# A change to a kernel

A Trainium2 kernel in raw Bass for eight cores. Each change is traced through the code before it is run; then its result is given, and at the end why.

## The inputs

From the reference program:

~~~python
kernel_name = 'mk_decoder_postln_d1_seqx_r8_95b9ea'
~~~

The reference program's inputs, by name, type and shape, before any split over the cores:

~~~text
x: float32 [16, 56, 256]
ctx_2048: float32 [16, 1500, 256]
mask_BxS2_ik0: int32 [16, 1500]
L0_attn_Wq: float32 [256, 256]
L0_attn_bq: float32 [256]
L0_attn_Wk: float32 [256, 128]
L0_attn_bk: float32 [128]
L0_attn_Wv: float32 [256, 128]
L0_attn_bv: float32 [128]
L0_attn_Wo: float32 [256, 256]
L0_attn_bo: float32 [256]
L0_attn_Wr: float32 [256, 16]
L0_attn_br: float32 [16]
L0_xattn_Wq: float32 [256, 256]
L0_xattn_bq: float32 [256]
L0_xattn_Wk: float32 [256, 256]
L0_xattn_bk: float32 [256]
L0_xattn_Wv: float32 [256, 256]
L0_xattn_bv: float32 [256]
L0_xattn_Wo: float32 [256, 256]
L0_xattn_bo: float32 [256]
L0_xattn_ln_gamma: float32 [256]
L0_xattn_ln_beta: float32 [256]
L0_xattn_residual_scale: float32 []
L0_ffn_weight_up: float32 [1024, 256]
L0_ffn_weight_down: float32 [256, 1024]
L0_ffn_norm_weight: float32 [256]
L0_ffn_gamma: float32 [256]
~~~

## The kernel

This version passes the check below. Parts that the changes do not touch are left out, as marked.

~~~python
from contextlib import ExitStack
import numpy as np
import concourse.bass as bass
from concourse import mybir
F32 = mybir.dt.float32
F32R = mybir.dt.float32r
BF16 = mybir.dt.bfloat16
I32 = mybir.dt.int32
ALU = mybir.AluOpType
ACT = mybir.ActivationFunctionType
AX = mybir.AxisListType
CORES = 8
BATCH, SEQ, D = 16, 56, 256
B = BATCH // CORES
CTX = 1500
NH, HD = 16, 16
NKV = 8
HID = 1024
SLOT = 64
KD = D // 128
HB = HID // 128
HG = 4
HN = HID // HG
CT = 125
NT = CTX // CT
NCH = 3
CH = CTX // NCH
TPC = NT // NCH
CHUNKS = B * NCH
PIECES = 2 + TPC
QUAD = 4 * SEQ
PAIR = 2 * SEQ
HQ = 2 * QUAD
RING = 4
PR = 5
CR = 3
CS = 4
WP = 4
FIRST = 4
TURN_AT, SCORE_AT, PROBS_AT = 8, 12, 19
EXP_AT = 14
LATE = 6
BETWEEN = 3
MAGNITUDE_TILES = (0, 0, 0, 1, 1, 2, 2, 3)
SUMS_AT = 4
TERNARY_TILES = (6, 7, 8, 10, 11, 12, 14, 16)
FINISH_TILES = (17, 19)
WARM_FIRST, WARM_OUT, WARM_NORM = 8, 3, 23
SCALE = float(HD) ** -0.5
CLIP = 50.0
EXP_MAX = float(np.exp(np.float64(CLIP)))
EXP_MIN = float(np.exp(np.float64(-CLIP)))
NEG = -1e30
MAGIC = 1.5 * 2.0 ** 23
QB = 127.0
R_BQK, R_BO1, R_EARLY = 0, 384, 640
R_BO2, R_LNG, R_LNB, R_NW, R_FG, R_LATE = 0, 256, 512, 768, 1024, 1280
K_ID, K_D8, K_D4, K_D2, K_DJ, K_DH, K_COS, K_SIN = 0, 128, 136, 140, 142, 144, 160, 176
C_BV1, C_BQ2, C_BK2, C_BV2, C_BR, C_RS = 192, 194, 196, 198, 200, 201
C_HALF = 202
K_ALL = 204
W_QK, W_V, W_R, W_FIRST = 0, 384, 512, 544
def spread(ap, axis, n):
    ap = ap.unsqueeze(axis)
    shape = list(ap.shape)
    shape[axis] = n
    return ap.to_broadcast(shape)
def build(nc, x, xT, ctx_in, mask, w_first, w_o, w_q2, w_k2, w_v2, w_o2, w_up, w_down,
          rows_early, rows_late, consts, out):
    with ExitStack() as ctx:
        def sb(name, shape, dt=F32):
            return ctx.enter_context(nc.sbuf_tensor(name, shape, dt))
        def sem(name):
            return ctx.enter_context(nc.semaphore(name))
        SC = ctx.enter_context(nc.psum_tensor("SC", [128, 2, 2, 512], F32))
        A = [ctx.enter_context(nc.psum_tensor(f"A{i}", [128, 512], F32)) for i in range(2)]
        W = [ctx.enter_context(nc.psum_tensor(f"W{i}", [128, 512], F32)) for i in range(2)]
        ring = [W[0], W[1], A[0], A[1]]
        S = [SC[:, i // 2, i % 2, :] for i in range(4)]
        kc = sb("kc", [128, K_ALL])
        ident = kc[:, K_ID:K_ID + 128]
        d8 = kc[:, K_D8:K_D8 + 8]
        d4 = kc[:, K_D4:K_D4 + 4]
        dj = kc[:, K_DJ:K_DJ + 2]
        dh = kc[0:SLOT, K_DH:K_DH + 16]
        rl = sb("rl", [128, R_LATE])
        sgam, lng_rs = (rl[:, r:r + D] for r in (R_FG, R_LNG))
        ones = sb("ones", [128, 128])
        warm_w = sb("warm_w", [128, 128], BF16)
        ones_b = sb("ones_b", [128, SLOT], BF16)
        half = sb("half", [128, 1])
        neg_half = sb("neg_half", [128, 1])
        neg_magic = sb("neg_magic", [128, 1])
        wo2 = sb("wo2", [128, KD, D])
        wk = [sb(f"wk_{s}", [128, KD, D], F32R) for s in ("hi", "lo")]
# ... lines 96 to 99 left out
        wdn = sb("wdn", [128, HB, D], F32R)
        wsum = sb("wsum", [128, 2, WP])
        wscale = sb("wscale", [128, 2])
        wpos = sb("wpos", [128, 2])
        wneg = sb("wneg", [128, 2])
        nbr = sb("nbr", [128, 1])
        rs = sb("rs", [128, 1])
        rs2 = sb("rs2", [128, 1])
        mski = sb("mski", [CT, B * NT], I32)
        mscale = sb("mscale", [CT, B * NT])
        mbias = sb("mbias", [CT, B * NT])
# ... lines 111 to 117 left out
        kst = [sb(f"kst{b}", [128, KD, CTX]) for b in range(B)]
        v2 = [sb(f"v2_{b}", [128, NT, NH // 2, 4, HD]) for b in range(B)]
        wk_raw, wv_raw = (sb(f"w{c}_raw", [128, KD * D])[:, :] for c in "kv")
        with ExitStack() as lent:
            def early(name, shape, dt=F32):
                return lent.enter_context(nc.sbuf_tensor(name, shape, dt))
# ... lines 124 to 143 left out
            m8 = early("m8", [SLOT, 8])
            negm = early("negm", [SLOT, SEQ], BF16)
            drop = early("drop", [SLOT, NH, SEQ], BF16)
            st_max = early("st_max", [128, NH])
            st_sum = early("st_sum", [128, NH])
            st_rec = early("st_rec", [128, NH])
            stats1 = early("stats1", [128, 6])
            mv1 = early("mv1", [128, 2])
            eps1 = early("eps1", [128, 1])
            rstd1 = early("rstd1", [128, 1])
        pe4 = pe[:, :].rearrange("p (g j k) -> p g j k", g=NKV, j=2)[:, :, :, 0:SEQ]
        pe3 = pe[:, :].rearrange("p (h k) -> p h k", k=SLOT)[:, :, 0:SEQ]
        qbd = [sb(f"qbd{b}", [128, KD, 4, SEQ]) for b in range(B)]
        P = [sb(f"P{i}", [CT, 2 * HQ]) for i in range(PR)]
        swapped = sb("swapped", [128, KD, SEQ])
        rec = sb("rec", [128, KD, SEQ])
        num = sb("num", [128, KD, SEQ])
        small = sb("small", [128, 36])
        stats2, mv2, stats3, mv3, stats4, mv4 = (
            small[:, o:o + n] for o, n in ((0, 6), (6, 2), (8, 6), (14, 2), (16, 6), (22, 2)))
        eps, eps3, rstd, rstd3, root, scale3 = (small[:, 24 + i:25 + i] for i in range(6))
        umax, least, unit, quant, s5 = (small[:, 30 + i:31 + i] for i in range(5))
        rows = craw[:, 0, :, :].rearrange("p k n -> p (k n)")
        dl, x2 = (rows[:, D * i:D * i + D] for i in range(2))
        rows_2 = craw[:, 1, :, :].rearrange("p k n -> p (k n)")
# ... lines 169 to 201 left out
        w_means = sem("w_means")
# ... lines 203 to 250 left out
        k_ready = sem("k_ready")
        v_ready = sem("v_ready")
        qbd_ready = sem("qbd_ready")
        s2_ready = sem("s2_ready")
        p2_exp = sem("p2_exp")
# ... lines 256 to 275 left out
        hTlo_ready = sem("hTlo_ready")
        dn_ready = sem("dn_ready")
        y3_steps = sem("y3_steps")
        y3_ready = sem("y3_ready")
        VALUES = range(2, PIECES)
        ORDER = [(n, r) for n in (0, 1) for r in VALUES] + [(0, 0)] + [(n, r) for n in (2, 3) for r in VALUES]
        ORDER += [(0, 1)] + [(n, r) for n in (1, 2, 3) for r in range(2)]
        BEFORE = len(ORDER)
        ORDER += [(4, r) for r in VALUES] + [(4, 0), (4, 1), (5, 2), (5, 3), (5, 4), (5, 5), (5, 0), (5, 1)]
        RINGS = [i % RING for i in range(BEFORE + LATE)]
        RINGS += [(3, 0, 1)[i % 3] for i in range(len(ORDER) - len(RINGS))]
        def column(p):
            r, h, i = p // 4, p // 2 % 2, p % 2
            return 4 * h + 2 * r + i
        def between(t):
            first = BEFORE + LATE + 2 * t
            return first, min(first + 2, len(ORDER))
        def bank_of(i):
            return ring[RINGS[i]]
        def last_piece(ring_bank, end):
            return max((j for j in range(end) if RINGS[j] == ring_bank), default=None)
        def k_count(i):
            return sum(r < 2 for _, r in ORDER[:i + 1])
        def v_count(i):
            return sum(r >= 2 for _, r in ORDER[:i + 1])
        def hT_group(part, g):
            n = HB // HG
            return hT[part][:, n * g:n * g + n, :].rearrange("p k n -> p (k n)")
        def steps_with(t, tiles):
            return [step for step, tile in enumerate(tiles) if tile == t]
        def ternary_part(i, part):
            n = KD * HID // WP
            return (up_raw, down_raw)[i], slice(n * part, n * part + n)
        def at(n, r):
            return ORDER.index((n, r))
        def chunk_end(n):
            return max(at(n, r) for r in range(PIECES)) + 1
        block = ctx.enter_context(nc.Block())
        @block.sync
        def _(sp):
            def chunk(n):
                if n >= CR:
                    sp.wait_ge(clo_ready, n - CR + 1)
                sp.dma_start(craw[:, n % CR, :, :], ctx_in[n, :, :, :]).then_inc(c_in[n % CR], 16)
# ... lines 320 to 324 left out
            sp.dma_start(w1[:, :, W_V:W_FIRST], w_first[:, :, W_V:W_FIRST]).then_inc(w1_rest_in, 16)
            sp.dma_start(kc[:, :], consts).then_inc(const_in, 16)
            sp.dma_start(re[:, :], rows_early.partition_broadcast(128)).then_inc(re_in, 16)
            sp.dma_start(wk_raw, w_k2).then_inc(wk_in, 16)
# ... lines 329 to 344 left out
        def _(te):
# ... lines 346 to 424 left out
            products = ((0, 0), (1, 0), (0, 1))
            def bank_free(ring_bank, end=len(ORDER)):
                before = last_piece(ring_bank, end)
                if before is not None:
                    if ORDER[before][1] < 2:
                        te.wait_ge(k_ready, k_count(before))
                    else:
                        te.wait_ge(v_ready, v_count(before))
            def product(i, s):
# ... lines 434 to 436 left out
                if s == 0:
                    te.wait_ge(chi_ready, n + 1)
                if n == 0 and r in (0, 2) and s < 2:
                    te.wait_ge((whi_ready, wlo_ready)[s], 2 - r // 2)
                if ci == 1:
                    te.wait_ge(clo_ready, n + 1)
                c = (chi, clo)[ci]
                for k in range(KD):
                    first, last = s == 0 and k == 0, s == 2 and k == KD - 1
                    if r < 2:
                        mm = te.matmul(bank[:, 0:CH], wk[wi][:, k, 128 * r:128 * r + 128],
                                       c[:, n % CS, k, :], start=first, stop=last)
                    else:
                        mm = te.matmul(bank[0:CT, 0:D], c[:, n % CS, k, CT * (r - 2):CT * (r - 1)],
                                       wv[wi][:, k, :], start=first, stop=last)
                if s == 2:
                    mm.then_inc(piece_ready, 1)
            def piece(i):
                bank_free(RINGS[i], i)
                for s in range(3):
                    product(i, s)
            def pieces(first, last):
                for i in range(first, last):
                    piece(i)
            def scores(t):
                b, i = divmod(t, NT)
                if i % TPC == 0:
                    te.wait_ge(k_ready, max(k_count(at(b * NCH + i // TPC, r)) for r in range(2)))
                if t >= 2:
                    te.wait_ge(p2_exp, t - 1)
                if i == 0:
                    te.wait_ge(qbd_ready, b + 1)
                for r in range(KD):
                    for h in range(2):
                        rows_h = slice(64 * h, 64 * h + 64)
                        mm = te.matmul(SC[0:CT, t % 2, h, QUAD * r:QUAD * r + QUAD],
                                       kst[b][rows_h, r, CT * i:CT * i + CT], qbd[b][rows_h, r, :, :],
                                       start=r == 0, stop=r == KD - 1)
                mm.then_inc(s2_ready, 1)
            def weigh(t):
                b, i = divmod(t, NT)
                te.wait_ge(p2_clip, t + 1)
                if i == 0:
                    te.wait_ge(set_den, b + 1)
                    bank_free(RING - B + b)
                if i % TPC == 0:
                    te.wait_ge(v_ready, max(v_count(at(b * NCH + i // TPC, r)) for r in range(2, PIECES)))
                for k in range(KD):
                    for e in range(2):
                        for g in range(4):
                            p = 4 * k + g
                            c = PAIR * column(p) + SEQ * e
                            mm = te.matmul(A[b][32 * g:32 * g + 32, SEQ * (2 * k + e):SEQ * (2 * k + e) + SEQ],
                                           v2[b][0:CT, i, p, 2 * e:2 * e + 2, :], P[t % PR][:, c:c + SEQ],
                                           start=i == 0 and k == e == 0, stop=i == NT - 1 and k == e == 1)
                mm.then_inc(pv_done, 1)
            def out_bias():
                te.wait_ge(rl_in, 16)
                te.wait_ge(wo2_in, 16)
                te.wait_ge(num_steps, 2)
                te.matmul(A[0][:, 0:D], ones[0:1, :], rl[0:1, R_BO2:R_BO2 + D], start=True, stop=False)
            def out_project():
                te.wait_ge(o2_ready, B)
                for k in range(KD):
                    mm = te.matmul(A[0][:, 0:D], o2T[:, k, :], wo2[:, k, :], start=False, stop=k == KD - 1)
                mm.then_inc(d3_ready, 1)
            def keep_warm(bank, n):
                for _ in range(n):
                    te.matmul(bank[:, 0:512], warm_w[:, :], spread(warm_w[:, :], 1, 4), start=True, stop=True)
            te.wait_ge(set_warm, 1)
            keep_warm(S[0], WARM_FIRST)
# ... lines 508 to 520 left out
            pieces(20, 21)
            stage1(6)
            pieces(21, 23)
            stage1(7)
            pieces(23, 24)
            stage1(8)
            pieces(24, between(0)[0])
            scores(0)
            scores(1)
            for t in range(B * NT):
                if t < BETWEEN:
                    pieces(*between(t))
                if t + 2 < B * NT:
                    scores(t + 2)
                weigh(t)
                if t == SUMS_AT:
                    bank_free(1)
                    te.wait_ge(w_abs, 2 * WP)
                    te.matmul(W[1][:, 0:2 * WP], ones[:, :], wsum[:, :, :].rearrange("p i w -> p (i w)"),
                              start=True, stop=True).then_inc(w_sums, 1)
            out_bias()
            keep_warm(SC[:, 1, 0, :], WARM_OUT)
            out_project()
            keep_warm(SC[:, 1, 0, :], WARM_NORM)
            te.wait_ge(w_ternary, 2 * WP)
            te.wait_ge(xq_ready, 1)
            for k in range(KD):
                te.transpose(W[k][:, 0:128], xn[:, 128 * k:128 * k + 128], ident).then_inc(xqT_ready, 1)
            for g in range(HG):
                for k in range(KD):
                    if g == 0:
# ... lines 552 to 554 left out
            def turn(g):
                te.wait_ge(h_ready, g + 1)
                for k in range(HN // 128):
                    mm = te.transpose(turned[g][:, 128 * k:128 * k + 128], th[:, HN * g + 128 * k:HN * g + 128 * k + 128],
                                      ident)
                mm.then_inc(hT_ready, 1)
            def down(g, part):
                te.wait_ge((hThi_ready, hTlo_ready)[part], g + 1)
                for k in range(HB // HG * g, HB // HG * (g + 1)):
                    mm = te.matmul(W[1][:, 0:D], hT[part][:, k, :], wdn[:, k, :],
                                   start=part == 0 and k == 0, stop=part == 1 and k == HB - 1)
                return mm
# ... lines 567 to 576 left out
        def _(se):
            def split_weights(i):
                hi, r, arrived = ((wv[0], wv_raw, wv_in), (wk[0], wk_raw, wk_in))[i]
                se.wait_ge(arrived, 16)
                se.copy(hi[:, :, :].rearrange("p k n -> p (k n)"), r).then_inc(whi_ready, 1)
            def take_piece(i):
                n, r = ORDER[i]
                b, c = divmod(n, NCH)
                bank = bank_of(i)
                se.wait_ge(piece_ready, i + 1)
                if r < 2:
                    se.activation(kst[b][:, r, CH * c:CH * c + CH], bank[:, 0:CH], ACT.Identity,
                                  bias=kc[:, C_BK2 + r:C_BK2 + r + 1]).then_inc(k_ready, 1)
                else:
                    se.copy(v2[b][0:CT, TPC * c + r - 2, :, 0:4:3, :],
                            bank[0:CT, 0:D].rearrange("p (g e d) -> p g e d", e=2, d=HD)).then_inc(v_ready, 1)
            def take_pieces(first, last):
                for i in range(first, last):
                    take_piece(i)
            def split_high(n):
                se.wait_ge(c_in[n % CR], 16 * (n // CR) + 16)
                if n >= CS:
                    se.wait_ge(piece_ready, chunk_end(n - CS))
                se.wait_ge(chi_ready, n)
                se.copy(chi[:, n % CS, :, :], craw[:, n % CR, :, :]).then_inc(chi_ready, 1)
            def magnitudes(i, part):
                r, arrived = ((up_raw, up_in), (down_raw, down_in))[i]
                o = (wup, wdn)[i][:, :, :].rearrange("p k n -> p (k n)")
                n = KD * HID // WP
                cols = slice(n * part, n * part + n)
                se.wait_ge(arrived, 16)
                se.activation(o[:, cols], r[:, cols], ACT.Abs, accum_out=wsum[:, i, part:part + 1]).then_inc(w_abs, 1)
            def exponentials(t):
                se.wait_ge(s2_ready, t + 1)
                if t >= PR:
                    se.wait_ge(pv_done, t - PR + 1)
                se.activation(P[t % PR][:, :].rearrange("p (a n) -> p a n", a=2), SC[0:CT, t % 2, :, 0:HQ], ACT.Exp,
                              bias=mbias[:, t:t + 1], scale=mscale[:, t:t + 1]).then_inc(p2_exp, 1)
            split_weights(0)
            split_high(1)
            take_pieces(0, FIRST)
            se.wait_ge(set_cols, 2)
            se.wait_ge(route_ready, 1)
            se.activation(er[:, :], S[1][0:SLOT, 0:SLOT], ACT.Exp, bias=nbr[0:SLOT, :], scale=-1.0).then_inc(er_ready, 1)
            split_weights(1)
            split_high(2)
            take_pieces(FIRST, TURN_AT)
            se.wait_ge(qT_ready, 1)
            se.copy(qT[:, :, :].rearrange("p j n -> p (j n)"), S[0][:, 0:256]).then_inc(qT_copied, 1)
            take_pieces(TURN_AT, 8)
            split_high(3)
            take_pieces(8, EXP_AT)
            se.wait_ge(s1_sub, 2)
            se.activation(pe3, pe3, ACT.Exp, scale=SCALE).then_inc(p1_exp, 1)
            take_pieces(EXP_AT, PROBS_AT)
            se.wait_ge(pT_ready, 1)
            se.copy(pT[:, 0:4, :].rearrange("p g n -> p (g n)"), S[0]).then_inc(pTa_copied, 1)
            take_pieces(19, 20)
            se.wait_ge(oT_ready, 1)
            for j in range(2):
                se.activation(oT[:, j, :], S[0][:, 128 * j:128 * j + 128], ACT.Identity,
                              bias=kc[:, C_BV1 + j:C_BV1 + j + 1]).then_inc(oT_copied, 1)
            take_pieces(20, 21)
            split_high(4)
            take_pieces(21, 22)
            se.wait_ge(x1T_ready, 1)
            se.copy(x1T[:, :, :].rearrange("p j n -> p (j n)"), S[2][:, 0:256]).then_inc(x1T_copied, 1)
            take_pieces(22, 24)
            se.wait_ge(q2_ready, 1)
            for r in range(KD):
                se.activation(q2[:, r, :], S[3][:, 128 * r:128 * r + 128], ACT.Identity,
                              bias=kc[:, C_BQ2 + r:C_BQ2 + r + 1]).then_inc(q2_copied, 1)
            take_pieces(24, 26)
            split_high(5)
            take_pieces(26, between(0)[0])
            se.wait_ge(set_mask, 2)
            for t in range(B * NT):
                exponentials(t)
                if 1 <= t <= BETWEEN:
                    take_pieces(*between(t - 1))
                for step in steps_with(t, MAGNITUDE_TILES):
                    magnitudes(*divmod(step, WP))
            se.wait_ge(xqT_ready, 1)
            se.activation(xqT[:, 0, :], W[0][:, 0:128], ACT.Identity, bias=neg_magic[:, :]).then_inc(xqT_copied[0], 1)
            se.wait_ge(s5_ready, 1)
            for g in range(HG):
                se.wait_ge(up_ready, g + 1)
                se.activation(th[:, HN * g:HN * g + HN], S[g][:, 0:HN], ACT.Tanh, scale=s5).then_inc(tanh_ready, 1)
            for g in range(HG):
                se.wait_ge(hT_ready, g + 1)
                se.copy(hT_group(0, g), turned[g][:, 0:HN]).then_inc(hThi_ready, 1)
            se.wait_ge(y3_ready, 1)
            se.dma_start(out[1, :, :], y3[SLOT:SLOT + SEQ, :]).then_inc(y_out, 16)
        @block.gpsimd
        def _(ge):
            ge.memset(ones[:, :], 1.0).then_inc(set_ones, 1)
            ge.memset(ones_b[:, :], 1.0).then_inc(set_ones, 1)
            ge.memset(neg_half[:, :], -0.5).then_inc(set_ones, 1)
# ... lines 675 to 678 left out
            def split_weights(i):
                hi, lo, r = ((wv[0], wv[1], wv_raw), (wk[0], wk[1], wk_raw))[i]
                ge.wait_ge(whi_ready, i + 1)
                ge.tensor_tensor(lo[:, :, :].rearrange("p k n -> p (k n)"), r,
                                 hi[:, :, :].rearrange("p k n -> p (k n)").bitcast(F32), ALU.subtract)\
                  .then_inc(wlo_ready, 1)
            def split_low(n):
                ge.wait_ge(chi_ready, n + 1)
                ge.wait_ge(clo_ready, n)
                if n >= CS:
                    ge.wait_ge(piece_ready, chunk_end(n - CS))
                ge.tensor_tensor(clo[:, n % CS, :, :], craw[:, n % CR, :, :], chi[:, n % CS, :, :].bitcast(F32),
                                 ALU.subtract).then_inc(clo_ready, 1)
# ... lines 692 to 699 left out
            ge.wait_ge(x_in, 16)
            ge.tensor_tensor(xb[:, :], xt[:, :], re[:, R_BO1:R_BO1 + D], ALU.add).then_inc(xb_ready, 1)
            ge.wait_ge(set_ones, 4)
            ge.wait_ge(y1_eps, 1)
# ... lines 704 to 711 left out
        def _(ve):
            heads = "p (h d) -> p h d"
            def split(n):
                ve.wait_ge(c_in[n], 16)
                ve.tensor_copy(chi[:, n, :, :], craw[:, n, :, :]).then_inc(chi_ready, 1)
                ve.wait_ge(chi_ready, n + 1)
                ve.tensor_tensor(clo[:, n, :, :], craw[:, n, :, :], chi[:, n, :, :].bitcast(F32), ALU.subtract)\
                  .then_inc(clo_ready, 1)
            sig = [0]
            def sig_step(ins):
                sig[0] += 1
                ins.then_inc(sig_steps, 1)
            def sig_wait():
                ve.wait_ge(sig_steps, sig[0])
            def route(part):
                if part == 0:
                    ve.wait_ge(er_ready, 1)
                    sig_step(ve.tensor_scalar(er[:, :], er[:, :], 1.0, None, ALU.add))
                    sig_wait()
                    sig_step(ve.reciprocal(sg[0][:, 0:SEQ], er[:, 0:SEQ]))
                elif part <= 4:
                    now, nxt = sg[0 if part == 1 else 1 + part % 2], sg[1 + (part - 1) % 2]
                    sig_wait()
                    sig_step(ve.max(m8[:, :], now[:, :]))
                    sig_wait()
                    sig_step(ve.match_replace(nxt[:, :], m8[:, :], now[:, :], -1.0))
                else:
                    sig_wait()
                    ve.tensor_scalar(negm[:, :], sg[2][:, 0:SEQ], 0.0, NEG, ALU.is_ge, ALU.mult).then_inc(negm_ready, 1)
            def ternary(step):
                i, part = divmod(step, WP)
                r, cols = ternary_part(i, part)
                o = (wup, wdn)[i][:, :, :].rearrange("p k n -> p (k n)")[:, cols]
                below = o if i == 0 else o.bitcast(F32)
                if step == 0:
                    ve.wait_ge(w_bounds, 2)
                ve.tensor_scalar(o, r[:, cols], wneg[:, i:i + 1], None, ALU.is_lt).then_inc(w_below, 1)
                ve.wait_ge(w_below, step + 1)
                ve.scalar_tensor_tensor(o, r[:, cols], wpos[:, i:i + 1], below, ALU.is_gt, ALU.subtract)\
                  .then_inc(w_ternary, 1)
            def queries(b):
                src = q2[:, :, SLOT * b:SLOT * b + SEQ]
                ve.wait_ge(q2_copied, KD)
                ve.tensor_tensor(qbd[b][:, :, :, :], spread(src, 2, 4), spread(spread(d4, 1, KD), 3, SEQ), ALU.mult)\
                  .then_inc(qbd_ready, 1)
            ve.memset(warm_w[:, :], 1.0).then_inc(set_warm, 1)
            ve.memset(pe[:, :], 0.0).then_inc(set_zero, 1)
            ve.memset(o2T[:, :, :], 0.0).then_inc(set_zero, 1)
            ve.memset(sg[0][:, SEQ:SEQ + 4], 2.0).then_inc(set_zero, 1)
            split(0)
            ve.wait_ge(const_in, 16)
            ve.tensor_scalar(nbr[:, :], kc[:, C_BR:C_BR + 1], -1.0, None, ALU.mult).then_inc(set_cols, 1)
            ve.tensor_scalar(rs[:, :], kc[:, C_RS:C_RS + 1], 0.0, 0.3, ALU.max, ALU.min).then_inc(set_cols, 1)
            ve.wait_ge(re_in, 16)
            ve.wait_ge(qk_ready, 1)
            ve.tensor_tensor(qk[:, :], S[2][:, 0:384], re[:, R_BQK:R_BQK + 384], ALU.add).then_inc(qk_biased, 1)
            q3, r3 = (a[:, :].rearrange(heads, d=HD) for a in (qk, qkr))
            ve.wait_ge(qk_biased, 1)
            for o, i in ((slice(0, 8), slice(8, 16)), (slice(8, 16), slice(0, 8))):
                ve.tensor_tensor(r3[:, :, o], q3[:, :, i], spread(kc[:, K_SIN + o.start:K_SIN + o.stop], 1, 24),
                                 ALU.mult).then_inc(rope_sin, 1)
            ve.tensor_tensor(rcos[:, :].rearrange(heads, d=HD), q3, spread(kc[:, K_COS:K_COS + HD], 1, 24), ALU.mult)\
              .then_inc(rope_cos, 1)
            ve.wait_ge(rope_cos, 1)
            ve.wait_ge(rope_sin, 2)
            ve.tensor_tensor(qkr[:, :], qkr[:, :], rcos[:, :], ALU.add).then_inc(roped, 1)
            route(0)
            ve.wait_ge(set_zero, 3)
# ... lines 780 to 787 left out
            for b in range(B):
                ve.tensor_tensor(vbd[:, b, :, :].rearrange("p g (j d) -> p g j d", j=2),
                                 spread(S[3][:, 128 + 128 * b:256 + 128 * b].rearrange("p (g d) -> p g d", d=HD), 2, 2),
                                 spread(spread(dj, 2, HD), 1, NKV), ALU.mult).then_inc(vbd_ready, 1)
            for j in range(2):
                ve.wait_ge(s1_ready, j + 1)
                s3 = S[j][:, 0:NKV * SEQ].rearrange("p (g k) -> p g k", g=NKV)
                ve.tensor_reduce(st_max[:, 8 * j:8 * j + 8], s3, AX.X, ALU.max).then_inc(s1_max, 1)
                ve.wait_ge(s1_max, j + 1)
                ve.tensor_tensor(pe4[:, :, j, :], s3, spread(st_max[:, 8 * j:8 * j + 8], 2, SEQ), ALU.subtract)\
                  .then_inc(s1_sub, 1)
            ve.wait_ge(mask_in, 16)
            ve.tensor_scalar(mbias[:, :], mski[:, :], 0.5, None, ALU.is_gt).then_inc(set_mask, 1)
            ve.wait_ge(set_mask, 1)
            ve.tensor_scalar(mscale[:, :], mbias[:, :], SCALE, None, ALU.mult).then_inc(mask_read, 1)
            ve.wait_ge(mask_read, 1)
            ve.tensor_scalar(mbias[:, :], mbias[:, :], CLIP, -CLIP, ALU.mult, ALU.add).then_inc(set_mask, 1)
            ve.wait_ge(rl_in, 16)
            ve.wait_ge(set_cols, 2)
            ve.tensor_scalar(lng_rs, lng_rs, rs[:, :], None, ALU.mult).then_inc(gain_ready, 1)
            ve.tensor_tensor(rs2[:, :], rs[:, :], rs[:, :], ALU.mult).then_inc(gain_ready, 1)
            ve.wait_ge(p1_exp, 1)
            ve.tensor_reduce(st_sum[:, :], pe3, AX.X, ALU.add).then_inc(p1_sum, 1)
            ve.wait_ge(p1_sum, 1)
            ve.reciprocal(st_rec[:, :], st_sum[:, :]).then_inc(p1_rec, 1)
            ve.wait_ge(p1_rec, 1)
            ve.tensor_tensor(pe3, pe3, spread(st_rec[:, :], 2, SEQ), ALU.mult).then_inc(p1_norm, 1)
            ve.wait_ge(pT_ready, 2)
            ve.tensor_copy(pT[:, 4:8, :].rearrange("p g n -> p (g n)"), S[1]).then_inc(pTb_copied, 1)
            ve.wait_ge(o1_ready, 1)
            ve.wait_ge(xb_ready, 1)
            ve.tensor_tensor(y1, S[1][:, 0:D], xb[:, :], ALU.add).then_inc(y1_ready, 1)
            ve.wait_ge(y1_ready, 1)
            ve.bn_stats(stats1[:, :], y1).then_inc(y1_stats, 1)
            ve.wait_ge(y1_stats, 1)
            ve.bn_aggr(mv1[:, :], stats1[:, :]).then_inc(y1_aggr, 1)
            ve.wait_ge(y1_aggr, 1)
            ve.tensor_scalar(eps1[:, :], mv1[:, 1:2], 1e-5, None, ALU.add).then_inc(y1_eps, 1)
            ve.wait_ge(y1_rstd, 1)
            ve.tensor_scalar(x1[:, :], y1, mv1[:, 0:1], rstd1[:, :], ALU.subtract, ALU.mult).then_inc(y1_normed, 1)
            queries(0)
            queries(1)
            ve.wait_ge(y1_normed, 1)
            ve.tensor_tensor(x1b[:, :], x1[:, :], rl[:, R_LNB:R_LNB + D], ALU.add).then_inc(x1b_ready, 1)
            def finish(b, part):
                blocks = A[b][:, 0:2 * PAIR].rearrange("p (k e q) -> p e k q", k=KD, e=2)
                low, high = (kc[:, C_HALF + e:C_HALF + e + 1] for e in range(2))
                if part == 0:
                    ve.wait_ge(pv_done, NT * (b + 1))
                    ve.tensor_scalar(swapped[:, :, :], blocks[:, 1], low, None, ALU.mult).then_inc(den_steps, 1)
                    ve.wait_ge(den_steps, 4 * b + 1)
                    ve.scalar_tensor_tensor(swapped[:, :, :], blocks[:, 0], high, swapped[:, :, :],
                                            ALU.mult, ALU.add).then_inc(den_steps, 1)
                    ve.wait_ge(den_steps, 4 * b + 2)
                    ve.stream_shuffle(rec[:, :, :], swapped[:, :, :], [(i + HD) % 32 for i in range(32)])\
                      .then_inc(den_steps, 1)
                    ve.tensor_scalar(num[:, :, :], blocks[:, 0], low, None, ALU.mult).then_inc(num_steps, 1)
                else:
                    ve.wait_ge(den_steps, 4 * b + 3)
                    ve.reciprocal(rec[:, :, :], rec[:, :, :]).then_inc(den_steps, 1)
                    ve.wait_ge(num_steps, 3 * b + 1)
                    ve.scalar_tensor_tensor(num[:, :, :], blocks[:, 1], high, num[:, :, :], ALU.mult, ALU.add)\
                      .then_inc(num_steps, 1)
                    ve.wait_ge(den_steps, 4 * b + 4)
                    ve.wait_ge(num_steps, 3 * b + 2)
                    ve.tensor_tensor(num[:, :, :], num[:, :, :], rec[:, :, :], ALU.mult).then_inc(num_steps, 1)
                    ve.wait_ge(num_steps, 3 * b + 3)
                    ve.tensor_tensor(o2T[:, :, SLOT * b:SLOT * b + SEQ], num[:, :, :],
                                     spread(kc[:, C_BV2:C_BV2 + KD], 2, SEQ), ALU.add).then_inc(o2_ready, 1)
            for t in range(B * NT):
                b, i = divmod(t, NT)
                ve.wait_ge(p2_exp, t + 1)
                ve.tensor_scalar(P[t % PR][:, :], P[t % PR][:, :], EXP_MAX, EXP_MIN, ALU.min, ALU.max).then_inc(p2_clip, 1)
                if t == SUMS_AT + 1:
                    ve.wait_ge(w_sums, 1)
                    ve.tensor_reduce(wscale[:, :], W[1][:, 0:2 * WP].rearrange("p (i w) -> p i w", w=WP), AX.X, ALU.add)\
                      .then_inc(w_means, 1)
                    ve.wait_ge(w_means, 1)
                    ve.tensor_scalar(wscale[:, :], wscale[:, :], 1.0 / (D * HID), 1e-8, ALU.mult, ALU.max)\
                      .then_inc(w_means, 1)
                    ve.wait_ge(w_means, 2)
                    ve.tensor_scalar(wpos[:, :], wscale[:, :], 0.5, None, ALU.mult).then_inc(w_bounds, 1)
                    ve.tensor_scalar(wneg[:, :], wscale[:, :], -0.5, None, ALU.mult).then_inc(w_bounds, 1)
                    ve.tensor_scalar(sgam, sgam, wscale[:, 1:2], None, ALU.mult)\
                      .then_inc(sgam_ready, 1)
                for step in steps_with(t, TERNARY_TILES):
                    ternary(step)
                for part in steps_with(t, FINISH_TILES):
                    finish(0, part)
            for part in range(2):
                finish(1, part)
            steps = [0]
            def step(ins):
                steps[0] += 1
                ins.then_inc(t_steps, 1)
            def wait_steps():
                ve.wait_ge(t_steps, steps[0])
# ... lines 885 to 890 left out
            wait_steps()
            ve.tensor_scalar(eps, mv2[:, 1:2], rs2[:, :], 1e-5, ALU.mult, ALU.add).then_inc(eps_ready, 1)
            step(ve.scalar_tensor_tensor(dl, A[0][:, 0:D], mv2[:, 0:1], lng_rs, ALU.subtract, ALU.mult))
            wait_steps()
# ... lines 895 to 901 left out
            mean, var = mv3[:, 0:1], mv3[:, 1:2]
            ve.tensor_scalar(eps, var, 1.0 + 1e-6, 1e-11, ALU.mult, ALU.add).then_inc(eps_ready, 1)
            step(ve.scalar_tensor_tensor(xn, x2, mean, rl[:, R_NW:R_NW + D], ALU.subtract, ALU.mult))
            ve.tensor_scalar(eps3, var, 1e-5, None, ALU.add).then_inc(eps_ready, 1)
            wait_steps()
            step(ve.tensor_reduce(umax, xn, AX.X, ALU.max, apply_absolute_value=True))
# ... lines 908 to 913 left out
            wait_steps()
            ve.tensor_scalar(xn, xn, quant, MAGIC, ALU.mult, ALU.add).then_inc(xq_ready, 1)
            ve.wait_ge(sgam_ready, 1)
            ve.wait_ge(w_bounds, 2)
            ve.wait_ge(pow_done, 3)
            ve.tensor_scalar(s5, unit, scale3, wpos[:, 0:1], ALU.mult, ALU.mult).then_inc(s5_ready, 1)
            ve.wait_ge(xqT_ready, 2)
            ve.tensor_scalar(xqT[:, 1, :], W[1][:, 0:128], -MAGIC, None, ALU.add).then_inc(xqT_copied[1], 1)
            ve.wait_ge(pow_done, 4)
            ve.tensor_scalar(x2, x2, mean, rstd3, ALU.subtract, ALU.mult).then_inc(x2_kept, 1)
            for g in range(HG):
                ve.wait_ge(tanh_ready, g + 1)
                units = th[:, HN * g:HN * g + HN]
                ve.scalar_tensor_tensor(units, units, 1.0, S[g][:, 0:HN], ALU.add, ALU.mult).then_inc(h_ready, 1)
            for g in range(HG):
                ve.wait_ge(hThi_ready, g + 1)
# ... lines 930 to 935 left out
            ve.wait_ge(y3_steps, 1)
            ve.scalar_tensor_tensor(y3, x2, 2.0, ffn, ALU.mult, ALU.add).then_inc(y3_steps, 1)
            ve.wait_ge(y3_steps, 2)
            ve.bn_stats(stats4, y3).then_inc(y3_steps, 1)
            ve.wait_ge(y3_steps, 3)
            ve.bn_aggr(mv4, stats4).then_inc(y3_steps, 1)
            ve.wait_ge(y3_steps, 4)
            ve.tensor_scalar(eps, mv4[:, 1:2], 1e-5, None, ALU.add).then_inc(eps_ready, 1)
            ve.wait_ge(pow_done, 5)
            ve.tensor_scalar(y3, y3, mv4[:, 0:1], rstd, ALU.subtract, ALU.mult).then_inc(y3_ready, 1)
def kernel(**inputs):
    import concourse.bacc as bacc
    from concourse.bass_utils import run_bass_kernel_spmd
    a = {k: np.asarray(v) for k, v in inputs.items()}
    def by_partition(w):
        return w.reshape(-1, 128, w.shape[1]).transpose(1, 0, 2)
    def flat(w):
        return by_partition(w).reshape(128, -1)
    order = np.concatenate([np.arange(HD) + HD * h for j in range(2) for h in range(j, NH, 2)])
    twice = np.concatenate([np.arange(HD) + HD * (h // 2) for h in range(NH)])
    w_r = np.zeros((D, 32), np.float32)
    w_r[:, :NH] = a["L0_attn_Wr"]
    p = np.arange(128)[:, None]
    consts = np.zeros((128, K_ALL), np.float32)
    consts[:, K_ID:K_ID + 128] = p == np.arange(128)
    consts[:, K_D8:K_D8 + 8] = p // HD == np.arange(8)
    consts[:, K_D4:K_D4 + 4] = (p // HD) % 4 == np.arange(4)
    consts[:, K_DJ:K_DJ + 2] = p // SLOT == np.arange(2)
    heads = np.concatenate([np.arange(j, NH, 2) for j in range(2)])
    consts[:, K_DH:K_DH + NH] = p % 32 == heads
    inv_freq = (1.0 / np.float32(1000000.0) ** (np.arange(0, HD, 2, dtype=np.float32) / HD)).astype(np.float32)
    freqs = (np.arange(SEQ, dtype=np.float32)[:, None] * inv_freq).astype(np.float32)
    for b in range(B):
        r = slice(SLOT * b, SLOT * b + SEQ)
        consts[r, K_COS:K_COS + HD] = np.tile(np.cos(freqs), 2)
        consts[r, K_SIN:K_SIN + HD] = np.concatenate([-np.sin(freqs), np.sin(freqs)], 1)
    consts[:, C_BV1:C_BV1 + 2] = a["L0_attn_bv"][twice].reshape(2, 128).T
    consts[:, C_BQ2:C_BQ2 + 2] = a["L0_xattn_bq"].reshape(2, 128).T
    consts[:, C_BK2:C_BK2 + 2] = a["L0_xattn_bk"].reshape(2, 128).T
    consts[:, C_BV2:C_BV2 + 2] = a["L0_xattn_bv"].reshape(2, 128).T
    for b in range(B):
        consts[32 * b:32 * b + NH, C_BR] = a["L0_attn_br"]
    consts[:, C_RS] = a["L0_xattn_residual_scale"]
    consts[:, C_HALF:C_HALF + 2] = p // HD % 2 == np.arange(2)
    shared = {
        "w_first": by_partition(np.concatenate(
            [a["L0_attn_Wq"][:, order], a["L0_attn_Wk"], a["L0_attn_Wv"], w_r], 1)),
        "w_o": by_partition(a["L0_attn_Wo"]),
# ... lines 984 to 1009 left out
    args = [nc.dram_tensor(f"in_{k}", feeds[0][f"in_{k}"].shape, mybir.dt.from_np(feeds[0][f"in_{k}"].dtype),
                           kind="ExternalInput").ap() for k in names]
    out = nc.dram_tensor("out", (B, SEQ, D), F32, kind="ExternalOutput").ap()
# ... lines 1013 to 1016 left out
~~~

## The check

Each version is built for the chip and then run in the instruction-level simulator with its race detector on. The run must end, and the outputs must be finite and agree with the reference within bounds. A version can fail by a data race, a semaphore race, a deadlock, NaN or inf, wrong values, a read of memory that it has not written, or a refusal by the build. The simulator fills memory that was never written with NaN and refuses most reads of bytes that still belong to an earlier tile. The race detector takes semaphore waits and drains, with what follows from them, as order. Queue order serves between TensorE's matmuls and transposes, except in the row-tile case below; on another engine it does not order a compute instruction's write after an earlier compute instruction's read, whatever the distance. It also counts as data races, when nothing orders them, two engines on one PSUM bank and 32-partition quadrant, reads included; two matmuls from different row tiles of one tiling mode into one bank and quadrant; and two Pool instructions in which different Q7 cores both read or both write the same 16 partitions, the cores being counted from each operand's start partition. A wait on an engine's compute instruction covers its earlier compute instructions. Most reads of SBUF or PSUM bytes last written under another tensor's name are refused, padding included.

## Change 1, to the kernel above

~~~diff
--- before.py
+++ after.py
@@ -41,9 +41,10 @@
 EXP_AT = 14
 LATE = 6
 BETWEEN = 3
-MAGNITUDE_TILES = (0, 0, 0, 1, 1, 2, 2, 3)
+TWO_SLOTS = 4
+MAGNITUDE_TILES = (None, None, None, None, 0, 1, 2, 3)
 SUMS_AT = 4
-TERNARY_TILES = (6, 7, 8, 10, 11, 12, 14, 16)
+TERNARY_TILES = (6, 7, 8, 9, 10, 11, 12, 13)
 FINISH_TILES = (17, 19)
 WARM_FIRST, WARM_OUT, WARM_NORM = 8, 3, 23
 SCALE = float(HD) ** -0.5
@@ -55,7 +56,7 @@
 QB = 127.0
 R_BQK, R_BO1, R_EARLY = 0, 384, 640
 R_BO2, R_LNG, R_LNB, R_NW, R_FG, R_LATE = 0, 256, 512, 768, 1024, 1280
-K_ID, K_D8, K_D4, K_D2, K_DJ, K_DH, K_COS, K_SIN = 0, 128, 136, 140, 142, 144, 160, 176
+K_ID, K_D8, K_DJ, K_DH, K_COS, K_SIN = 0, 128, 142, 144, 160, 176
 C_BV1, C_BQ2, C_BK2, C_BV2, C_BR, C_RS = 192, 194, 196, 198, 200, 201
 C_HALF = 202
 K_ALL = 204
@@ -72,15 +73,15 @@
             return ctx.enter_context(nc.sbuf_tensor(name, shape, dt))
         def sem(name):
             return ctx.enter_context(nc.semaphore(name))
-        SC = ctx.enter_context(nc.psum_tensor("SC", [128, 2, 2, 512], F32))
+        SC = ctx.enter_context(nc.psum_tensor("SC", [128, 3, 2, 512], F32))
         A = [ctx.enter_context(nc.psum_tensor(f"A{i}", [128, 512], F32)) for i in range(2)]
-        W = [ctx.enter_context(nc.psum_tensor(f"W{i}", [128, 512], F32)) for i in range(2)]
+        W = [SC[:, 2, i, :] for i in range(2)]
         ring = [W[0], W[1], A[0], A[1]]
         S = [SC[:, i // 2, i % 2, :] for i in range(4)]
         kc = sb("kc", [128, K_ALL])
         ident = kc[:, K_ID:K_ID + 128]
         d8 = kc[:, K_D8:K_D8 + 8]
-        d4 = kc[:, K_D4:K_D4 + 4]
+        d2 = kc[:, C_HALF:C_HALF + 2]
         dj = kc[:, K_DJ:K_DJ + 2]
         dh = kc[0:SLOT, K_DH:K_DH + 16]
         rl = sb("rl", [128, R_LATE])
@@ -153,7 +154,7 @@
             rstd1 = early("rstd1", [128, 1])
         pe4 = pe[:, :].rearrange("p (g j k) -> p g j k", g=NKV, j=2)[:, :, :, 0:SEQ]
         pe3 = pe[:, :].rearrange("p (h k) -> p h k", k=SLOT)[:, :, 0:SEQ]
-        qbd = [sb(f"qbd{b}", [128, KD, 4, SEQ]) for b in range(B)]
+        qbd = [sb(f"qbd{b}", [128, KD, 2, SEQ]) for b in range(B)]
         P = [sb(f"P{i}", [CT, 2 * HQ]) for i in range(PR)]
         swapped = sb("swapped", [128, KD, SEQ])
         rec = sb("rec", [128, KD, SEQ])
@@ -285,8 +286,14 @@
         RINGS = [i % RING for i in range(BEFORE + LATE)]
         RINGS += [(3, 0, 1)[i % 3] for i in range(len(ORDER) - len(RINGS))]
         def column(p):
-            r, h, i = p // 4, p // 2 % 2, p % 2
-            return 4 * h + 2 * r + i
+            r, rg = divmod(p, 4)
+            return 4 * (rg % 2) + 2 * (rg // 2) + r
+        def slot_of(t):
+            return t % 2 if t < TWO_SLOTS else (t - TWO_SLOTS + 2) % 3
+        def use_before(t):
+            return max((j for j in range(t) if slot_of(j) == slot_of(t)), default=None)
+        def ahead(t):
+            return min(t + (2 if t < TWO_SLOTS - 2 else 3), B * NT)
         def between(t):
             first = BEFORE + LATE + 2 * t
             return first, min(first + 2, len(ORDER))
@@ -458,20 +465,30 @@
             def pieces(first, last):
                 for i in range(first, last):
                     piece(i)
-            def scores(t):
-                b, i = divmod(t, NT)
-                if i % TPC == 0:
-                    te.wait_ge(k_ready, max(k_count(at(b * NCH + i // TPC, r)) for r in range(2)))
-                if t >= 2:
-                    te.wait_ge(p2_exp, t - 1)
-                if i == 0:
-                    te.wait_ge(qbd_ready, b + 1)
+            def scores(u):
+                if u < B * NT:
+                    b, i = divmod(u, NT)
+                    if i % TPC == 0:
+                        te.wait_ge(k_ready, max(k_count(at(b * NCH + i // TPC, r)) for r in range(2)))
+                    if i == 0:
+                        te.wait_ge(qbd_ready, b + 1)
+                    if use_before(u) is not None:
+                        te.wait_ge(p2_exp, use_before(u) + 1)
+                    if u == TWO_SLOTS:
+                        bank_free(0)
+                        bank_free(1)
+                if u > 0:
+                    te.wait_ge(s2_ready, u)
                 for r in range(KD):
-                    for h in range(2):
-                        rows_h = slice(64 * h, 64 * h + 64)
-                        mm = te.matmul(SC[0:CT, t % 2, h, QUAD * r:QUAD * r + QUAD],
-                                       kst[b][rows_h, r, CT * i:CT * i + CT], qbd[b][rows_h, r, :, :],
-                                       start=r == 0, stop=r == KD - 1)
+                    for rg in range(4):
+                        t = u - rg // 2
+                        if 0 <= t < B * NT:
+                            b, i = divmod(t, NT)
+                            rows_g = slice(32 * rg, 32 * rg + 32)
+                            c = QUAD * (rg // 2) + PAIR * r
+                            mm = te.matmul(SC[0:CT, slot_of(t), rg % 2, c:c + PAIR],
+                                           kst[b][rows_g, r, CT * i:CT * i + CT], qbd[b][rows_g, r, :, :],
+                                           start=rg < 2 and r == 0, stop=rg >= 2 and r == KD - 1)
                 mm.then_inc(s2_ready, 1)
             def weigh(t):
                 b, i = divmod(t, NT)
@@ -479,6 +496,8 @@
                 if i == 0:
                     te.wait_ge(set_den, b + 1)
                     bank_free(RING - B + b)
+                    if b == 1:
+                        te.wait_ge(w_means, 1)
                 if i % TPC == 0:
                     te.wait_ge(v_ready, max(v_count(at(b * NCH + i // TPC, r)) for r in range(2, PIECES)))
                 for k in range(KD):
@@ -530,13 +549,13 @@
             for t in range(B * NT):
                 if t < BETWEEN:
                     pieces(*between(t))
-                if t + 2 < B * NT:
-                    scores(t + 2)
+                for u in range(ahead(t - 1) + 1 if t else 2, ahead(t) + 1):
+                    scores(u)
                 weigh(t)
                 if t == SUMS_AT:
-                    bank_free(1)
+                    bank_free(3)
                     te.wait_ge(w_abs, 2 * WP)
-                    te.matmul(W[1][:, 0:2 * WP], ones[:, :], wsum[:, :, :].rearrange("p i w -> p (i w)"),
+                    te.matmul(A[1][:, 0:2 * WP], ones[:, :], wsum[:, :, :].rearrange("p i w -> p (i w)"),
                               start=True, stop=True).then_inc(w_sums, 1)
             out_bias()
             keep_warm(SC[:, 1, 0, :], WARM_OUT)
@@ -607,10 +626,10 @@
                 se.wait_ge(arrived, 16)
                 se.activation(o[:, cols], r[:, cols], ACT.Abs, accum_out=wsum[:, i, part:part + 1]).then_inc(w_abs, 1)
             def exponentials(t):
-                se.wait_ge(s2_ready, t + 1)
+                se.wait_ge(s2_ready, t + 2)
                 if t >= PR:
                     se.wait_ge(pv_done, t - PR + 1)
-                se.activation(P[t % PR][:, :].rearrange("p (a n) -> p a n", a=2), SC[0:CT, t % 2, :, 0:HQ], ACT.Exp,
+                se.activation(P[t % PR][:, :].rearrange("p (a n) -> p a n", a=2), SC[0:CT, slot_of(t), :, 0:HQ], ACT.Exp,
                               bias=mbias[:, t:t + 1], scale=mscale[:, t:t + 1]).then_inc(p2_exp, 1)
             split_weights(0)
             split_high(1)
@@ -648,6 +667,8 @@
                               bias=kc[:, C_BQ2 + r:C_BQ2 + r + 1]).then_inc(q2_copied, 1)
             take_pieces(24, 26)
             split_high(5)
+            for part in range(WP):
+                magnitudes(0, part)
             take_pieces(26, between(0)[0])
             se.wait_ge(set_mask, 2)
             for t in range(B * NT):
@@ -752,7 +773,7 @@
             def queries(b):
                 src = q2[:, :, SLOT * b:SLOT * b + SEQ]
                 ve.wait_ge(q2_copied, KD)
-                ve.tensor_tensor(qbd[b][:, :, :, :], spread(src, 2, 4), spread(spread(d4, 1, KD), 3, SEQ), ALU.mult)\
+                ve.tensor_tensor(qbd[b][:, :, :, :], spread(src, 2, 2), spread(spread(d2, 1, KD), 3, SEQ), ALU.mult)\
                   .then_inc(qbd_ready, 1)
             ve.memset(warm_w[:, :], 1.0).then_inc(set_warm, 1)
             ve.memset(pe[:, :], 0.0).then_inc(set_zero, 1)
@@ -860,7 +881,7 @@
                 ve.tensor_scalar(P[t % PR][:, :], P[t % PR][:, :], EXP_MAX, EXP_MIN, ALU.min, ALU.max).then_inc(p2_clip, 1)
                 if t == SUMS_AT + 1:
                     ve.wait_ge(w_sums, 1)
-                    ve.tensor_reduce(wscale[:, :], W[1][:, 0:2 * WP].rearrange("p (i w) -> p i w", w=WP), AX.X, ALU.add)\
+                    ve.tensor_reduce(wscale[:, :], A[1][:, 0:2 * WP].rearrange("p (i w) -> p i w", w=WP), AX.X, ALU.add)\
                       .then_inc(w_means, 1)
                     ve.wait_ge(w_means, 1)
                     ve.tensor_scalar(wscale[:, :], wscale[:, :], 1.0 / (D * HID), 1e-8, ALU.mult, ALU.max)\
@@ -959,7 +980,6 @@
     consts = np.zeros((128, K_ALL), np.float32)
     consts[:, K_ID:K_ID + 128] = p == np.arange(128)
     consts[:, K_D8:K_D8 + 8] = p // HD == np.arange(8)
-    consts[:, K_D4:K_D4 + 4] = (p // HD) % 4 == np.arange(4)
     consts[:, K_DJ:K_DJ + 2] = p // SLOT == np.arange(2)
     heads = np.concatenate([np.arange(j, NH, 2) for j in range(2)])
     consts[:, K_DH:K_DH + NH] = p % 32 == heads
~~~

### Trace

1. The hunks in order.
 - Constants: `TWO_SLOTS = 4`; `MAGNITUDE_TILES` now places only steps 4..7 at tiles 0..3; `TERNARY_TILES` is denser; `K_D4` and `K_D2` are dropped.
 - PSUM: `SC` grows to [128, 3, 2, 512], which is 6 banks. `W` becomes the view `SC[:, 2, i, :]`. With `A[0]` and `A[1]` the total is still 8 banks.
 - `d2` replaces `d4` and reads columns `C_HALF`..`C_HALF+1` of `kc`. `qbd` shrinks to [128, 2, 2, 56].
 - `column` is remapped; `slot_of`, `use_before` and `ahead` are new.
 - `scores(u)` uses four 32-row groups, serves tiles u and u-1, and waits on `s2_ready`, `p2_exp`, `k_ready` and `bank_free`.
 - `weigh` waits for `w_means` at b == 1.
 - The tile loop issues `scores` by `ahead`. The sums matmul moves to `A[1]`.
 - `exponentials(t)` waits for `s2_ready` at t + 2 and reads `slot_of(t)`.
 - ScalarE runs `magnitudes(0, part)` four times before `take_pieces(26, ...)`.
 - `queries` multiplies by `d2`; the reduce reads `A[1]`; the host drops the `K_D4` columns.

2. Constants. B = 2, CTX = 1500, CT = 125, so NT = 12 and B*NT = 24. NCH = 3, TPC = 4, PIECES = 6, QUAD = 224, PAIR = 112, HQ = 448. `C_HALF` is 202 and `K_ALL` is 204, so `d2` stays in bounds. The host fills it with `p // HD % 2 == np.arange(2)`: each 32-row group holds two 16-row heads, and `d2` selects one. `const_in` is awaited on VectorE long before `queries`. The new name has a writer.

3. Does `column` match the new layout? In `scores`, row group rg of half r lands in bank rg % 2 at 224*(rg//2) + 112*r. In units of PAIR, with 448 columns per bank in P, that is 4*(rg%2) + 2*(rg//2) + r. `column(p)` with r, rg = divmod(p, 4) gives the same. `weigh` uses p = 4k + g, so k = r and g = rg. The mapping agrees.

4. Do row tiles collide in one bank? Within `scores(u)`, groups 0 and 1 write banks 0 and 1 of `slot_of(u)`, while groups 2 and 3 write banks 0 and 1 of `slot_of(u-1)`. Slots: 0,1,0,1 for t = 0..3, then 2,0,1,2,... Neighbours always differ (3 gives 1, 4 gives 2). A second row tile reaches a bank one call later, and `te.wait_ge(s2_ready, u)` covers the last matmul of `scores(u-1)` and its earlier ones. No overlap.

5. Accumulation bits. `start=rg < 2 and r == 0` is first in each bank. The Trainium skill's page "PSUM — Partial Sum Buffer" says such a matmul clears the bits of the whole bank in the written quadrants, and a later one without the flag overwrites where bits are clear. Columns 112, 224 and 336 of that bank are written once each after the clear, so they are overwritten. The values are right.

6. The issue order of `scores`. Before the loop: `scores(0)`, `scores(1)`.
 - t = 0: range(2, 3), so u = 2.
 - t = 1: range(3, 4), so u = 3.
 - t = 2: `ahead(1)` = 3 and `ahead(2)` = 5, so u = 4 and 5.
 - t = 3: u = 6. A middle trip, t = 10, issues u = 13.
 - t = 21: u = 24, the flush call. t = 22 and 23: nothing.
 In total there are 25 increments of `s2_ready`. `exponentials(23)` needs 25, which can be met at the end.

7. The piece schedule. ORDER: 8 entries for chunks 0 and 1, `(0, 0)`, 8 more, `(0, 1)`, then 6, so BEFORE = 24. Indices 24..27 are (4,2)..(4,5), 28 is (4,0), 29 is (4,1), 30..33 are (5,2)..(5,5), 34 is (5,0), and 35 is (5,1). RINGS of 30..35 are 3, 0, 1, 3, 0, 1. `between(0)` = (30, 32), `between(1)` = (32, 34), `between(2)` = (34, 36).

8. ScalarE order: `take_pieces(26, 30)`, exponentials(0), exponentials(1), pieces 30 and 31, exponentials(2), pieces 32 and 33, exponentials(3), pieces 34 and 35. The line is `if 1 <= t <= BETWEEN: take_pieces(*between(t - 1))`, placed after `exponentials(t)`.

9. First trips against each other.
 - exponentials(0) needs `s2_ready` 2: `scores(1)`, issued before the loop.
 - `scores(2)` has `use_before` 0 and needs `p2_exp` 1, which follows.
 - exponentials(1) needs 3: `scores(2)` gives it. Pieces 30 and 31 are then taken.
 - `scores(3)` needs `p2_exp` 2; met. exponentials(2) needs 4: `scores(3)` gives it. Pieces 32 and 33 are then taken.
 - At t = 2 TensorE issues piece 34 (ring 0, previous user 31, taken) and piece 35 (ring 1, previous user 32, taken). Both can run.

10. Can `scores(4)` run? It holds `if u == TWO_SLOTS: bank_free(0); bank_free(1)`. With the default end = 36, `last_piece(0, 36)` is 34 and `last_piece(1, 36)` is 35. Both have r < 2, so the waits are `k_ready` >= `k_count(34)` = 11 and `k_ready` >= `k_count(35)` = 12.
 The count of `k_ready` before ScalarE takes piece 34 is 10: indices 8, 17, six at 18..23, then 28 and 29. `k_ready` is raised only in `take_piece` among the printed lines. Pieces 34 and 35 are taken after exponentials(3).
 exponentials(3) begins with `se.wait_ge(s2_ready, t + 2)`, so it needs 5. `scores(0)`..`scores(3)` give 4, and the fifth increment belongs to `scores(4)`.

11. Is there an escape from that circle? TensorE stands in `scores(4)` waiting for `k_ready` 11. ScalarE stands at exponentials(3) waiting for `s2_ready` 5. Each engine's waits sit in its own program order, so neither passes its wait. `ahead(2)` places u = 4 right after `pieces(34, 36)`, and no other printed line raises either semaphore to the value needed. In the old code exponentials(3) needed only 4, which `scores(3)` supplied without any wait for the last pieces. The extra tile of lag and the new bank wait together close the cycle, on every schedule.

12. Remaining places, briefly.
 - The four `magnitudes(0, part)` calls wait for `up_in` before exponentials(0). The DMA that raises it and the storage behind `up_raw` are in left-out lines, so nothing is concluded there.
 - The sums matmul at t = 4 targets `A[1]` after `bank_free(3)`, whose last piece is 33, a value piece; that is a satisfiable wait.
 - `weigh(12)` rewrites `A[1]` only after `w_means` 1, so the reduce has already read it.
 - Ternary steps 0..3 at t = 6..9 follow the bounds computed at t = 5.
 - `S[g]` for the FFN is still `SC` slots 0 and 1.

13. Weighing. Layout, accumulation and bank hand-over hold up. The cycle of steps 10 and 11 is met at tile 2 on TensorE and tile 3 on ScalarE and depends on no timing; everything after it is never reached. `kernel` and `product` are partly left out and `stage1`'s definition wholly, but no printed part of them adds a `k_ready` increment. The forecast is that the run never ends: a deadlock between `scores(4)` and `exponentials(3)`.

Verdict before the run: it deadlocks (chance of passing: 2 in 100).

### Result

The version deadlocked.

~~~text
DeadlockException: Deadlock detected!
simulate(): machine quiescent with 28 timeline(s) still parked — deadlock:
  core 0 I-1372: parked on SemWait { wait: SyncWait { sync_type: semaphore, id: 181, ant_name: Some("s2_ready"), wait_mode: sem_ge_imm, wait_value: Some(5), wait_reg: None }, receive_overhead_ns: 8 }
  core 0 I-1497: parked on SemWait { wait: SyncWait { sync_type: semaphore, id: 191, ant_name: Some("eps_ready"), wait_mode: sem_ge_imm, wait_value: Some(1), wait_reg: None }, receive_overhead_ns: 35 }
  core 0 I-1608: parked on SemWait { wait: SyncWait { sync_type: semaphore, id: 182, ant_name: Some("p2_exp"), wait_mode: sem_ge_imm, wait_value: Some(4), wait_reg: None }, receive_overhead_ns: 7 }
[cut]
~~~

## Trying a fix

Steps 10 and 11 found this: `s2_ready` 5 is the wait of `exponentials(3)`, and `p2_exp` 4 is VectorE's for tile 3. ScalarE must take pieces 34 and 35 before `exponentials(3)`; taking them earlier keeps the bank waits that `scores(4)` needs.

~~~diff
--- before.py
+++ after.py
@@ -674,6 +674,6 @@
             for t in range(B * NT):
                 exponentials(t)
-                if 1 <= t <= BETWEEN:
-                    take_pieces(*between(t - 1))
+                if t < BETWEEN:
+                    take_pieces(*between(t))
                 for step in steps_with(t, MAGNITUDE_TILES):
                     magnitudes(*divmod(step, WP))
~~~

ScalarE now takes pieces 34 and 35 after `exponentials(2)`, so `k_ready` reaches 12 without `s2_ready` 5. TensorE issues each pair before the `scores` call that follows it, and the previous pieces of those banks are already taken, so no new circle forms. Order and totals of the pieces stay the same. The remaining risk is a fault in the later tiles or left-out lines, such as the storage behind `up_raw`, that the deadlock hid. Chance of passing: 84 in 100.

The patched version passed the check.

The run confirms that the deadlock is gone and that no second fault shows in the check; the patched version was not run on a chip. The patch cures the fault and keeps all of change 1. It gives up the slack by which ScalarE took each late pair one tile later. Another place is `TWO_SLOTS`: by the code, 5 delays the bank waits until `scores(5)`. That was not tried.

## Why change 1 failed

The deciding rule comes from the code: each engine meets its waits in program order, so a bank's last user must be released before the wait that depends on that bank's next use.

Before change 1 ScalarE took the late pieces at the same tiles. What protected the order was that `exponentials(3)` needed only `scores(3)`, and no TensorE wait for pieces 34 and 35 stood before that call. The first such wait was `bank_free(1)` after `weigh(4)`; the first in a `scores` call was in `scores(20)`, for chunk 5. A chip would hang too, by the code; not run.

The trace in hindsight. The forecast was right. Steps 10 and 11 decided it; recounted, both hold, as do the order and rings of pieces 30 to 35 in step 7 and the 25 `s2_ready` increments in step 6. The printed message confirms the ScalarE side; the TensorE wait on `k_ready` is a reading of the code, which the pass of the patched version bears out. Step 12 left the storage behind `up_raw` and its DMA open because those lines are left out. That pass shows that the early `magnitudes` calls, which the patch keeps, are acceptable to the check.

To carry over. When a change makes a consumer wait one tile further ahead and gives a producer a new wait for a bank's last user, write both engines' program orders side by side and check that the consumer releases that bank before its wait for the delayed tile.
